# First full version of a cross-attention plus top-2 MoE layer in raw Bass: five hand-synchronised engine programs with split-fp32r projections, linear attention and routed experts

A Trainium2 kernel in raw Bass, reviewed for correctness before it was run.

## The reference

~~~python
import numpy as np
import jax
import jax.numpy as jnp
def _softmax(x, axis=-1):
    return jax.nn.softmax(x, axis=axis)
def _gelu(x):
    return jax.nn.gelu(x, approximate=True)
def _silu(x):
    return jax.nn.silu(x)
def _sigmoid(x):
    return jax.nn.sigmoid(x)
def _layernorm(x, axis=-1, eps=1e-05):
    m = jnp.mean(x, axis=axis, keepdims=True)
    v = jnp.var(x, axis=axis, keepdims=True)
    return (x - m) / jnp.sqrt(v + eps)
def _scatter_add(tgt, idx, src, axis=0):
    return tgt.at[idx].add(src)
def _segment_sum(src, seg, n):
    return jax.ops.segment_sum(src, seg, n)
kernel_name = 'mk_xattn_ffn_d1_seqx_r4_b990bf'
def setup_inputs(seed: int=0):
    np.random.seed(seed)
    _w = jnp.asarray
    def _rec_inputs():
        import jax
        import jax.numpy as jnp
        _rk = jax.random.key(seed)
        x = -0.000125 + 0.9999 * jax.random.normal(jax.random.fold_in(_rk, 1), (4, 512, 512), jnp.float32)
        _lenS = 512 - jax.random.randint(jax.random.fold_in(_rk, 7), (4,), 0, max(1, 512 // 4) + 1, jnp.int32)
        _lenS2 = 1024 - jax.random.randint(jax.random.fold_in(_rk, 8), (4,), 0, max(1, 1024 // 4) + 1, jnp.int32)
        _ctx_2048P = jax.random.normal(jax.random.fold_in(_rk, 11), (4, 16, 512), jnp.float32)
        _ctx_2048c = jax.random.dirichlet(jax.random.fold_in(_rk, 511), 0.3 * jnp.ones((16,), jnp.float32), (4, 1024))
        _ctx_2048t = jnp.einsum('bsk,bkd->bsd', _ctx_2048c, _ctx_2048P)
        _ctx_2048t = _ctx_2048t * jax.lax.rsqrt(jnp.mean(jnp.square(_ctx_2048t)) + 1e-12) * 0.953939
        ctx_2048 = -1.52775e-05 + 0.999936 * (_ctx_2048t + 0.3 * jax.random.normal(jax.random.fold_in(_rk, 611), (4, 1024, 512), jnp.float32))
        return (x, ctx_2048)
    x, ctx_2048 = _rec_inputs()
    def _L0_xattn_setup():
        import jax, jax.numpy as jnp
        import numpy as np
        EPS = 1e-06
        NUM_HEADS = 16
        def _feature_map(x):
            return jnp.where(x > 0, x + 1.0, jnp.exp(x))
        key = jax.random.key(seed)
        ks = jax.random.split(key, 7)
        B, L, S, D = (4, 1024, 1024, 512)
        sc = 1.0 / np.sqrt(D)
        return {'query': jax.random.normal(ks[0], (B, L, D), jnp.float32), 'kv': jax.random.normal(ks[1], (B, S, D), jnp.float32), 'Wq': jax.random.normal(ks[2], (D, D), jnp.float32) * sc, 'Wg': jax.random.normal(ks[3], (D, D), jnp.float32) * sc, 'bg': jnp.ones((D,), jnp.float32), 'Wkv': jax.random.normal(ks[4], (2 * D, D), jnp.float32) * sc, 'Wo': jax.random.normal(ks[5], (D, D), jnp.float32) * sc}
    _L0_xattn_all = _L0_xattn_setup()
    _L0_xattn_in = {k: v for k, v in _L0_xattn_all.items() if k in ('Wq', 'Wg', 'bg', 'Wkv', 'Wo')}
    del _L0_xattn_all
    def _L0_ffn_setup():
        import jax, jax.numpy as jnp
        import numpy as np
        K_TOP = 2
        key = jax.random.key(seed)
        k0, k1, k2 = jax.random.split(key, 3)
        B, S, D, E, F = (4, 512, 512, 8, 512)
        x = jax.random.normal(k0, (B, S, D), dtype=jnp.float32)
        Wr = jax.random.normal(k1, (D, E), dtype=jnp.float32) * 0.02
        We = jax.random.normal(k2, (E, D, F), dtype=jnp.float32) * 0.02
        be = jnp.zeros((E, F), dtype=jnp.float32)
        return {'x': x, 'Wr': Wr, 'We': We, 'be': be}
    _L0_ffn_all = _L0_ffn_setup()
    _L0_ffn_in = {k: v for k, v in _L0_ffn_all.items() if k in ('Wr', 'We', 'be')}
    del _L0_ffn_all
    return {'x': x, 'ctx_2048': ctx_2048, 'L0_xattn_Wq': _L0_xattn_in['Wq'], 'L0_xattn_Wg': _L0_xattn_in['Wg'], 'L0_xattn_bg': _L0_xattn_in['bg'], 'L0_xattn_Wkv': _L0_xattn_in['Wkv'], 'L0_xattn_Wo': _L0_xattn_in['Wo'], 'L0_ffn_Wr': _L0_ffn_in['Wr'], 'L0_ffn_We': _L0_ffn_in['We'], 'L0_ffn_be': _L0_ffn_in['be']}
def reference(x, ctx_2048, L0_xattn_Wq, L0_xattn_Wg, L0_xattn_bg, L0_xattn_Wkv, L0_xattn_Wo, L0_ffn_Wr, L0_ffn_We, L0_ffn_be):
    import jax
    import jax.numpy as jnp
    def _L0_xattn_ref(query, kv, Wq, Wg, bg, Wkv, Wo):
        import jax, jax.numpy as jnp
        import numpy as np
        EPS = 1e-06
        NUM_HEADS = 16
        def _feature_map(x):
            return jnp.where(x > 0, x + 1.0, jnp.exp(x))
        B, L, D = query.shape
        S = kv.shape[1]
        H = NUM_HEADS
        hd = D // H
        q = query @ Wq.T
        gate = jax.nn.sigmoid(query @ Wg.T + bg)
        kvp = kv @ Wkv.T
        k, v = jnp.split(kvp, 2, axis=-1)
        q = _feature_map(q.reshape(B, L, H, hd).transpose(0, 2, 1, 3))
        k = _feature_map(k.reshape(B, S, H, hd).transpose(0, 2, 1, 3))
        v = v.reshape(B, S, H, hd).transpose(0, 2, 1, 3)
        kv_summary = jnp.einsum('bhsd,bhse->bhde', k, v)
        k_sum = k.sum(axis=-2)
        z = 1.0 / (jnp.einsum('bhld,bhd->bhl', q, k_sum)[..., None] + EPS)
        attn = jnp.einsum('bhld,bhde->bhle', q, kv_summary) * z
        attn = attn.transpose(0, 2, 1, 3).reshape(B, L, D)
        out = attn * gate @ Wo.T
        return out
    def _L0_ffn_ref(x, Wr, We, be):
        import jax, jax.numpy as jnp
        import numpy as np
        K_TOP = 2
        logits = jnp.einsum('bsd,de->bse', x, Wr)
        w, sel = jax.lax.top_k(logits, K_TOP)
        w = jax.nn.softmax(w, axis=-1)
        E = We.shape[0]
        gate = jnp.einsum('bsk,bske->bse', w, jax.nn.one_hot(sel, E, dtype=w.dtype))
        out = jnp.zeros(x.shape[:2] + (We.shape[2],), dtype=x.dtype)
        for e in range(E):
            out = out + gate[..., e:e + 1] * (jnp.einsum('bsd,df->bsf', x, We[e]) + be[e])
        return out
    x = x + _L0_xattn_ref(_layernorm(x, axis=-1), ctx_2048, L0_xattn_Wq, L0_xattn_Wg, L0_xattn_bg, L0_xattn_Wkv, L0_xattn_Wo)
    x = x + _L0_ffn_ref(_layernorm(x, axis=-1), L0_ffn_Wr, L0_ffn_We, L0_ffn_be)
    return x
_drawn_inputs = setup_inputs
def setup_inputs(seed=0):
    import zlib
    import numpy as np
    out = dict(_drawn_inputs(seed))
    spreads = {'L0_xattn_bg': (1.0, 0.2), 'L0_ffn_be': (0.0, 0.1)}
    factors = {}
    for name, (base, spread) in spreads.items():
        noise = np.random.default_rng([zlib.crc32(name.encode()), seed]).standard_normal(out[name].shape)
        drawn = base * np.exp(spread * noise) if base else spread * noise
        out[name] = jnp.asarray(drawn.astype(out[name].dtype))
    for name, factor in factors.items():
        out[name] = (out[name] * factor).astype(out[name].dtype)
    return out
~~~

## The kernel

A first version; none has passed the check yet.

The kernel computes gated linear cross-attention and a top-2 mixture of experts for four batches. Each engine has its own instruction stream inside a per-batch loop, and every hand-over goes through a counting semaphore; most targets inside that loop come from `nth(name, b, i)`. Projections split operands into an fp32r high part and remainder and use three matmuls per K tile. Context transposes, layer norm of x and the K/V projections are interleaved, so that x is transposed while the last context tiles are still being projected.

~~~python
from contextlib import ExitStack
import concourse.bass as bass
from concourse import mybir
F32 = mybir.dt.float32
F32R = mybir.dt.float32r
U32 = mybir.dt.uint32
ALU = mybir.AluOpType
ACT = mybir.ActivationFunctionType
P = 128
HEADS = 16
ATTN_EPS = 1e-6
NORM_EPS = 1e-5
def xattn_moe_kernel(nc, x, ctx_in, wq, wg, bg, wkv, wo, wr, we, be, out):
    B, L, D = x.shape
    S = ctx_in.shape[1]
    E = we.shape[0]
    KT = D // P
    ST = S // P
    TT = L // P
    G = D // P
    HG = HEADS // G
    HD = D // HEADS
    CW = P + HG
    assert L == D == 512 and S % (2 * P) == 0 and E == 8
    with ExitStack() as stack:
        def sb(name, shape, dt=F32):
            return stack.enter_context(nc.sbuf_tensor(name, shape, dt))
        def sem(name):
            return stack.enter_context(nc.semaphore(name))
        wraw = sb("wraw", [P, 2, 4, D])
        w_hi = sb("w_hi", [P, 5, KT, D], F32R)
        w_lo = sb("w_lo", [P, 5, KT, D], F32R)
        WK, WV, WQ, WG, WO = range(5)
        wr_sb = sb("wr_sb", [P, KT, E])
        bias_raw = sb("bias_raw", [64, D])
        bias = sb("bias", [64, D], F32R)
        pick = sb("pick", [64, 1 + E, P], F32R)
        ident = sb("ident", [P, P])
        mask = sb("mask", [P, CW])
        iota8 = sb("iota8", [P, E])
        mhalf = sb("mhalf", [P, TT])
        ctx_raw = sb("ctx_raw", [P, 2, 2, D])
        ctxT_hi = sb("ctxT_hi", [P, 2, KT, P], F32R)
        ctxT_lo = sb("ctxT_lo", [P, 2, KT, P], F32R)
        expk = sb("expk", [P, 2, D])
        khat = sb("khat", [P, 2, D])
        vones = sb("vones", [P, 2, G, CW])
        kvbd = sb("kvbd", [P, G, CW])
        x_raw = sb("x_raw", [P, TT, D])
        xn = sb("xn", [P, 2, D])
        xT_hi = sb("xT_hi", [P, KT, L], F32R)
        xT_lo = sb("xT_lo", [P, KT, L], F32R)
        expq = expk
        qhat = sb("qhat", [P, G, L])
        gate = sb("gate", [P, TT, D])
        pick_raw = gate[0:64, :, :].rearrange("p t d -> p (t d)")[:, 0:(1 + E) * P].rearrange("p (n c) -> p n c", n=1 + E)
        num = sb("num", [P, 2, D])
        ag = sb("ag", [P, 2, D])
        agT_hi = sb("agT_hi", [P, 2, KT, P], F32R)
        agT_lo = sb("agT_lo", [P, 2, KT, P], F32R)
        x2 = sb("x2", [P, TT, D])
        x2n = xn
        x2T = qhat[:, :, :].rearrange("p t (k c) -> p t k c", k=KT)
        stats = sb("stats", [P, 6])
        mv = sb("mv", [P, 2, TT, 2])
        rstd = sb("rstd", [P, 2, TT])
        den = sb("den", [P, 2, HEADS])
        z = sb("z", [P, 2, HEADS])
        route = sb("route", [P, 64])
        routei = sb("routei", [P, 8], U32)
        egate = sb("egate", [P, TT, E])
        tp = [stack.enter_context(nc.psum_tensor(f"tp{i}", [P, KT, P], F32)) for i in range(2)]
        pj = [stack.enter_context(nc.psum_tensor(f"pj{i}", [P, D], F32)) for i in range(4)]
        kvp = [stack.enter_context(nc.psum_tensor(f"kvp{i}", [P, 2, CW], F32)) for i in range(2)]
        w_loaded = [sem(f"w_loaded{i}") for i in range(2)]
        small_loaded = sem("small_loaded")
        x_loaded = sem("x_loaded")
        ctx_loaded = [sem(f"ctx_loaded{i}") for i in range(2)]
        we_loaded = [sem(f"we_loaded{i}") for i in range(2)]
        stored = sem("stored")
        consts = sem("consts")
        turned, hi_done, lo_done = sem("turned"), sem("hi_done"), sem("lo_done")
        k_done, v_done, kv_done = sem("k_done"), sem("v_done"), sem("kv_done")
        q_done, g_done, at_done = sem("q_done"), sem("g_done"), sem("at_done")
        wo_done, logit_done, moe_done = sem("wo_done"), sem("logit_done"), sem("moe_done")
        expk_done, mink_done, khat_done, v_copied = sem("expk_done"), sem("mink_done"), sem("khat_done"), sem("v_copied")
        kvbd_done = sem("kvbd_done")
        expq_done, minq_done, qhat_done, gate_done = sem("expq_done"), sem("minq_done"), sem("qhat_done"), sem("gate_done")
        mean_done, xn_done = sem("mean_done"), sem("xn_done")
        num_done, ag_done = sem("num_done"), sem("ag_done")
        x2_done, mean2_done, x2n_done = sem("x2_done"), sem("mean2_done"), sem("x2n_done")
        logit_copied, gap_done, gap_exp = sem("logit_copied"), sem("gap_done"), sem("gap_exp")
        egate_done = sem("egate_done")
        acc_done = sem("acc_done")
        dve_step, pool_step = sem("dve_step"), sem("pool_step")
        UNITS = ST + 3 * TT
        PER = {
            "turned": UNITS, "hi": UNITS, "lo": UNITS, "k": ST, "v": ST, "kv": 1, "q": G, "g": TT,
            "at": TT, "wo": TT, "logit": TT, "moe": E * TT, "expk": ST, "mink": ST, "khat": ST,
            "v_copied": ST, "kvbd": 1, "expq": G, "minq": G, "qhat": G, "gate": TT, "mean": 1, "xn": TT,
            "num": TT, "ag": TT, "x2": TT, "mean2": TT, "x2n": TT, "logit_copied": TT, "gap": TT,
            "gap_exp": TT, "egate": TT, "acc": E * TT,
        }
        SEMS = {
            "turned": turned, "hi": hi_done, "lo": lo_done, "k": k_done, "v": v_done, "kv": kv_done,
            "q": q_done, "g": g_done, "at": at_done, "wo": wo_done, "logit": logit_done, "moe": moe_done,
            "expk": expk_done, "mink": mink_done, "khat": khat_done, "v_copied": v_copied,
            "kvbd": kvbd_done, "expq": expq_done, "minq": minq_done, "qhat": qhat_done,
            "gate": gate_done, "mean": mean_done, "xn": xn_done, "num": num_done, "ag": ag_done,
            "x2": x2_done, "mean2": mean2_done, "x2n": x2n_done, "logit_copied": logit_copied,
            "gap": gap_done, "gap_exp": gap_exp, "egate": egate_done, "acc": acc_done,
        }
        def nth(name, b, i):
            return (b + 1) * PER[name] + i + 1
        USES = []
        for i in range(ST):
            USES += [("khat", i), ("v_copied", i)]
        USES += [("qhat", g) for g in range(G)]
        USES += [("gate", t) for t in range(TT)]
        for t in range(TT):
            USES += [("num", t), ("num", t)]
        USES += [("x2", t) for t in range(TT)]
        USES += [("logit_copied", t) for t in range(TT)]
        USES += [("acc", i) for i in range(E * TT)]
        assert len(USES) % 4 == 0
        FIRST_Q, FIRST_G = 2 * ST, 2 * ST + G
        FIRST_AT = FIRST_G + TT
        FIRST_WO = FIRST_AT + 2 * TT
        FIRST_LOGIT = FIRST_WO + TT
        FIRST_MOE = FIRST_LOGIT + TT
        X0, AG0, Z0 = ST, ST + TT, ST + 2 * TT
        block = stack.enter_context(nc.Block())
        @block.sync
        def _(sp):
            srcs = [wkv[0:D, :], wkv[D:2 * D, :], wq, wg, wo]
            for n, src in enumerate(srcs):
                if n >= 2:
                    sp.wait_ge(lo_done, KT * (n - 1))
                sp.dma_start(wraw[:, n % 2, :, :], src.rearrange("(a p) d -> p a d", p=P)).then_inc(w_loaded[n % 2], 16)
                if n == 0:
                    sp.dma_start(wr_sb[:, :, :], wr.rearrange("(k p) e -> p k e", p=P)).then_inc(small_loaded, 16)
                    sp.wait_ge(consts, 1)
                    for row in (0, 32):
                        sp.dma_start(bias_raw[row:row + 1, :], bg.rearrange("(a d) -> a d", a=1)).then_inc(small_loaded, 16)
                        sp.dma_start(bias_raw[row + 1:row + 1 + E, :], be).then_inc(small_loaded, 16)
            sp.wait_ge(lo_done, 5 * KT)
            with sp.Fori(0, B) as b:
                sp.wait_ge(x2_done, nth("x2", b, -1))
                sp.dma_start(x_raw[:, :, :], x[b, :, :].rearrange("(t p) d -> p t d", p=P)).then_inc(x_loaded, 16)
                for j in range(ST // 2):
                    sp.wait_ge(lo_done, nth("lo", b, 2 * j - 3) if j >= 2 else nth("lo", b, -1))
                    sp.dma_start(ctx_raw[:, j % 2, :, :],
                                 ctx_in[b, 2 * j * P:(2 * j + 2) * P, :].rearrange("(t p) d -> p t d", p=P)).then_inc(ctx_loaded[j % 2], 16)
                for e in range(E):
                    sp.wait_ge(moe_done, nth("moe", b, (e - 1) * TT - 1))
                    sp.dma_start(wraw[:, e % 2, :, :], we[e, :, :].rearrange("(k p) f -> p k f", p=P)).then_inc(we_loaded[e % 2], 16)
                for t in range(TT):
                    sp.wait_ge(acc_done, nth("acc", b, (E - 1) * TT + t))
                    sp.dma_start(out[b, t * P:(t + 1) * P, :], x2[:, t, :]).then_inc(stored, 16)
            sp.wait_ge(stored, 16 * B * TT)
        @block.gpsimd
        def _(pool):
            for name in ("mink", "minq", "xn", "x2n", "ag"):
                pool.sem_inc(SEMS[name], PER[name])
            nc.gpsimd.memset(bias_raw[:, :], 0.0).then_inc(consts, 1)
            nc.gpsimd.memset(ident[:, :], 0.0).then_inc(pool_step, 1)
            nc.gpsimd.memset(mask[:, :], 1.0).then_inc(pool_step, 1)
            nc.gpsimd.memset(pick_raw[:, :, :], 0.0).then_inc(pool_step, 1)
            nc.gpsimd.memset(mhalf[:, :], -0.5).then_inc(pool_step, 1)
            nc.gpsimd.memset(vones[:, :, :, P:CW], 1.0).then_inc(consts, 1)
            nc.gpsimd.iota(iota8[:, :], pattern=[[1, E]], base=0, channel_multiplier=0,
                           allow_small_or_imprecise_dtypes=True).then_inc(consts, 1)
            pool.wait_ge(pool_step, 4)
            for row in (0, 32):
                nc.gpsimd.affine_select(out=pick_raw[:, :, :], in_=pick_raw[:, :, :], compare_op=ALU.not_equal, fill=1.0,
                                        base=-row, pattern=[[-1, 1 + E], [0, P]], channel_multiplier=1).then_inc(pool_step, 1)
                pool.wait_ge(pool_step, 5 + row // 32)
            nc.gpsimd.tensor_copy(pick[:, :, :], pick_raw[:, :, :]).then_inc(consts, 1)
            nc.gpsimd.affine_select(out=ident[:, :], in_=ident[:, :], compare_op=ALU.not_equal, fill=1.0,
                                    base=0, pattern=[[-1, P]], channel_multiplier=1).then_inc(consts, 1)
            m4 = mask[:, 0:P].rearrange("p (h e) -> p h e", h=HG)
            for n, (ap, pat) in enumerate(((m4, [[-HD, HG], [0, HD]]), (mask[:, P:CW], [[-HD, HG]]))):
                nc.gpsimd.affine_select(out=ap, in_=ap, compare_op=ALU.is_ge, fill=0.0, base=0,
                                        pattern=pat, channel_multiplier=1).then_inc(pool_step, 1)
                pool.wait_ge(pool_step, 7 + 2 * n)
                nc.gpsimd.affine_select(out=ap, in_=ap, compare_op=ALU.is_ge, fill=0.0, base=HD - 1,
                                        pattern=[[-s, c] for s, c in pat], channel_multiplier=-1).then_inc(pool_step, 1)
                pool.wait_ge(pool_step, 8 + 2 * n)
            nc.gpsimd.memset(rstd[:, :, :], 0.0).then_inc(consts, 1)
            STEPS = 2 + 2 * TT
            base = 10
            with pool.Fori(0, B) as b:
                def rsqrt(slot, t0, nt, k):
                    nc.gpsimd.tensor_scalar(rstd[:, slot, t0:t0 + nt], mv[:, slot, t0:t0 + nt, 1], NORM_EPS, None,
                                            ALU.add).then_inc(pool_step, 1)
                    pool.wait_ge(pool_step, b * STEPS + base + k + 1)
                    nc.gpsimd.tensor_tensor(rstd[:, slot, t0:t0 + nt], rstd[:, slot, t0:t0 + nt], mhalf[:, 0:nt],
                                            ALU.pow).then_inc(pool_step, 1)
                    pool.wait_ge(pool_step, b * STEPS + base + k + 2)
                def min_k(i):
                    pool.wait_ge(expk_done, nth("expk", b, i))
                    nc.gpsimd.tensor_scalar(expk[:, i % 2, :], expk[:, i % 2, :], 1.0, None, ALU.min).then_inc(mink_done, 1)
                def norm_x(t):
                    pool.wait_ge(turned, nth("turned", b, X0 + t - 2 if t >= 2 else -1))
                    nc.gpsimd.tensor_scalar(xn[:, t % 2, :], x_raw[:, t, :], mv[:, 0, t, 0:1], rstd[:, 0, t:t + 1],
                                            ALU.subtract, ALU.mult).then_inc(xn_done, 1)
                for i in range(ST):
                    min_k(i)
                    if i == 3:
                        pool.wait_ge(mean_done, nth("mean", b, 0))
                        rsqrt(0, 0, TT, 0)
                    if i in (4, 5):
                        norm_x(i - 4)
                norm_x(2)
                norm_x(3)
                for g in range(G):
                    pool.wait_ge(expq_done, nth("expq", b, g))
                    nc.gpsimd.tensor_scalar(expq[:, g % 2, :], expq[:, g % 2, :], 1.0, None, ALU.min).then_inc(minq_done, 1)
                for t in range(TT):
                    pool.wait_ge(num_done, nth("num", b, t))
                    pool.wait_ge(gate_done, nth("gate", b, t))
                    pool.wait_ge(turned, nth("turned", b, AG0 + t - 2 if t >= 2 else -1))
                    nc.gpsimd.tensor_tensor(ag[:, t % 2, :], num[:, t % 2, :], gate[:, t, :], ALU.mult).then_inc(ag_done, 1)
                for t in range(TT):
                    pool.wait_ge(mean2_done, nth("mean2", b, t))
                    rsqrt(1, t, 1, 2 + 2 * t)
                    pool.wait_ge(turned, nth("turned", b, Z0 + t - 2 if t >= 2 else -1))
                    nc.gpsimd.tensor_scalar(x2n[:, t % 2, :], x2[:, t, :], mv[:, 1, t, 0:1], rstd[:, 1, t:t + 1],
                                            ALU.subtract, ALU.mult).then_inc(x2n_done, 1)
        @block.scalar
        def _(act):
            for name in ("hi", "expk", "v_copied", "expq", "gate", "gap_exp"):
                if name != "hi":
                    act.sem_inc(SEMS[name], PER[name])
            for n in range(5):
                for k in range(KT):
                    act.wait_ge(turned, n * KT + k + 1)
                    nc.scalar.copy(w_hi[:, n, k, :], tp[(n * KT + k) % 2][:, :, :].rearrange("p a c -> p (a c)")).then_inc(hi_done, 1)
            with act.Fori(0, B) as b:
                def high(u, dst):
                    act.wait_ge(turned, nth("turned", b, u))
                    nc.scalar.copy(dst, tp[u % 2][:, :, :]).then_inc(hi_done, 1)
                def high_c(i):
                    act.wait_ge(v_done, nth("v", b, i - 2))
                    high(i, ctxT_hi[:, i % 2, :, :])
                def high_x(t):
                    high(X0 + t, xT_hi[:, :, t * P:(t + 1) * P])
                for i in range(ST):
                    if i == 0:
                        high_c(0)
                    if i + 1 < ST:
                        high_c(i + 1)
                    if i == ST - 2:
                        high_x(0)
                    if i == ST - 1:
                        high_x(1)
                        high_x(2)
                    act.wait_ge(k_done, nth("k", b, i))
                    act.wait_ge(khat_done, nth("khat", b, i - 2)) if i >= 2 else act.wait_ge(qhat_done, nth("qhat", b, i - 2))
                    nc.scalar.activation(expk[:, i % 2, :], pj[(2 * i) % 4][:, :], ACT.Exp).then_inc(expk_done, 1)
                    act.wait_ge(v_done, nth("v", b, i))
                    if i >= 2:
                        act.wait_ge(kv_done, b * ST + i - 1)
                    nc.scalar.copy(vones[:, i % 2, :, 0:P], pj[(2 * i + 1) % 4][:, :].rearrange("p (g c) -> p g c", g=G)).then_inc(v_copied, 1)
                high_x(3)
                for g in range(G):
                    act.wait_ge(q_done, nth("q", b, g))
                    act.wait_ge(qhat_done, nth("qhat", b, g - 2)) if g >= 2 else act.wait_ge(khat_done, nth("khat", b, ST + g - 2))
                    nc.scalar.activation(expq[:, g % 2, :], pj[(FIRST_Q + g) % 4][:, :], ACT.Exp).then_inc(expq_done, 1)
                for t in range(TT):
                    act.wait_ge(g_done, nth("g", b, t))
                    nc.scalar.activation(gate[:, t, :], pj[(FIRST_G + t) % 4][:, :], ACT.Sigmoid).then_inc(gate_done, 1)
                for t in range(TT):
                    act.wait_ge(wo_done, nth("wo", b, t - 2))
                    high(AG0 + t, agT_hi[:, t % 2, :, :])
                for t in range(TT):
                    high(Z0 + t, x2T[:, t, :, :])
                    act.wait_ge(gap_done, nth("gap", b, t))
                    nc.scalar.activation(route[:, 17:18], route[:, 16:17], ACT.Exp).then_inc(gap_exp, 1)
        @block.vector
        def _(dve):
            for name in ("khat", "kvbd", "qhat", "mean", "num", "x2", "mean2", "logit_copied", "gap", "egate", "acc"):
                dve.sem_inc(SEMS[name], PER[name])
            for n in range(5):
                for k in range(KT):
                    dve.wait_ge(hi_done, n * KT + k + 1)
                    nc.vector.tensor_tensor(w_lo[:, n, k, :], tp[(n * KT + k) % 2][:, :, :].rearrange("p a c -> p (a c)"),
                                            w_hi[:, n, k, :].bitcast(F32), ALU.subtract).then_inc(lo_done, 1)
            dve.wait_ge(small_loaded, 80)
            dve.wait_ge(consts, 1)
            nc.vector.tensor_copy(bias[:, :], bias_raw[:, :]).then_inc(dve_step, 1)
            dve.wait_ge(dve_step, 1)
            nc.vector.tensor_tensor(bias[32:64, :], bias_raw[32:64, :], bias[32:64, :].bitcast(F32),
                                    ALU.subtract).then_inc(consts, 1)
            STEPS_Q = 2 * TT + 2 * TT + 2 * TT + 8 * TT
            base = 1
            with dve.Fori(0, B) as b:
                count = [0]
                def link(ins):
                    count[0] += 1
                    ins.then_inc(dve_step, 1)
                    dve.wait_ge(dve_step, b * STEPS_Q + base + count[0])
                def low(u, dst, hi):
                    dve.wait_ge(hi_done, nth("hi", b, u))
                    nc.vector.tensor_tensor(dst, tp[u % 2][:, :, :], hi.bitcast(F32), ALU.subtract).then_inc(lo_done, 1)
                def low_c(i):
                    low(i, ctxT_lo[:, i % 2, :, :], ctxT_hi[:, i % 2, :, :])
                def low_x(t):
                    low(X0 + t, xT_lo[:, :, t * P:(t + 1) * P], xT_hi[:, :, t * P:(t + 1) * P])
                def stats_x(t):
                    if t == 0:
                        dve.wait_ge(x_loaded, b * 16 + 16)
                        dve.wait_ge(xn_done, nth("xn", b, -1))
                    link(nc.vector.bn_stats(stats[:, :], x_raw[:, t, :]))
                    agg = nc.vector.bn_aggr(mv[:, 0, t, :], stats[:, :])
                    if t < TT - 1:
                        link(agg)
                    else:
                        agg.then_inc(mean_done, 1)
                for i in range(ST):
                    if i == 0:
                        low_c(0)
                    if i + 1 < ST:
                        low_c(i + 1)
                    if i == ST - 2:
                        low_x(0)
                    if i == ST - 1:
                        low_x(1)
                        low_x(2)
                    dve.wait_ge(mink_done, nth("mink", b, i))
                    if i >= 2:
                        dve.wait_ge(kv_done, b * ST + i - 1)
                    nc.vector.scalar_tensor_tensor(khat[:, i % 2, :], pj[(2 * i) % 4][:, :], 1.0, expk[:, i % 2, :],
                                                   ALU.add, ALU.max).then_inc(khat_done, 1)
                    if i < TT:
                        stats_x(i)
                low_x(3)
                dve.wait_ge(kv_done, b * ST + ST)
                for h in range(2):
                    m = mask[:, :].rearrange("p (a c) -> p a c", a=1).broadcast_to((P, 2, CW))
                    last = nc.vector.tensor_tensor(kvbd[:, 2 * h:2 * h + 2, :], kvp[h][:, :, :], m, ALU.mult)
                last.then_inc(kvbd_done, 1)
                for g in range(G):
                    dve.wait_ge(minq_done, nth("minq", b, g))
                    nc.vector.scalar_tensor_tensor(qhat[:, g, :], pj[(FIRST_Q + g) % 4][:, :], 1.0, expq[:, g % 2, :],
                                                   ALU.add, ALU.max).then_inc(qhat_done, 1)
                def attend(t):
                    dve.wait_ge(at_done, nth("at", b, t))
                    for h in range(2):
                        last = nc.vector.tensor_scalar(
                            den[:, t % 2, 8 * h:8 * h + 8].rearrange("p (g c) -> p g c", g=2),
                            pj[(FIRST_AT + 2 * t + h) % 4][:, 0:2 * CW].rearrange("p (g c) -> p g c", g=2)[:, :, P:CW],
                            ATTN_EPS, None, ALU.add)
                    link(last)
                    link(nc.vector.reciprocal(z[:, t % 2, :], den[:, t % 2, :]))
                    dve.wait_ge(ag_done, nth("ag", b, t - 2))
                    for h in range(2):
                        for g in range(2):
                            zz = z[:, t % 2, 8 * h + 4 * g:8 * h + 4 * g + 4].rearrange("p (c a) -> p c a", a=1)
                            last = nc.vector.tensor_tensor(
                                num[:, t % 2, (2 * h + g) * P:(2 * h + g + 1) * P].rearrange("p (c e) -> p c e", c=HG),
                                pj[(FIRST_AT + 2 * t + h) % 4][:, g * CW:g * CW + P].rearrange("p (c e) -> p c e", c=HG),
                                zz.broadcast_to((P, HG, HD)), ALU.mult)
                    last.then_inc(num_done, 1)
                def low_a(t):
                    low(AG0 + t, agT_lo[:, t % 2, :, :], agT_hi[:, t % 2, :, :])
                def residual(t):
                    dve.wait_ge(wo_done, nth("wo", b, t))
                    nc.vector.tensor_tensor(x2[:, t, :], pj[(FIRST_WO + t) % 4][:, :], x_raw[:, t, :], ALU.add).then_inc(x2_done, 1)
                    dve.wait_ge(x2_done, nth("x2", b, t))
                    link(nc.vector.bn_stats(stats[:, :], x2[:, t, :]))
                    nc.vector.bn_aggr(mv[:, 1, t, :], stats[:, :]).then_inc(mean2_done, 1)
                    dve.wait_ge(mean2_done, nth("mean2", b, t))
                attend(0)
                attend(1)
                low_a(0)
                attend(2)
                low_a(1)
                attend(3)
                dve.wait_ge(stored, b * 16 * TT + 0) if False else None
                residual(0)
                low_a(2)
                residual(1)
                low_a(3)
                residual(2)
                residual(3)
                def router(t):
                    lg, top, gap, ex = route[:, 0:8], route[:, 8:16], route[:, 16:17], route[:, 17:18]
                    tot, w1, w2, idf, one = route[:, 18:19], route[:, 19:20], route[:, 20:21], route[:, 24:32], route[:, 32:40]
                    dve.wait_ge(logit_done, nth("logit", b, t))
                    nc.vector.tensor_copy(lg, pj[(FIRST_LOGIT + t) % 4][:, 0:E]).then_inc(logit_copied, 1)
                    dve.wait_ge(logit_copied, nth("logit_copied", b, t))
                    link(nc.vector.max(top, lg))
                    nc.vector.tensor_tensor(gap, top[:, 1:2], top[:, 0:1], ALU.subtract).then_inc(gap_done, 1)
                    link(nc.vector.max_index(routei[:, :], top, lg))
                    link(nc.vector.tensor_copy(idf, routei[:, :]))
                    dve.wait_ge(gap_exp, nth("gap_exp", b, t))
                    link(nc.vector.tensor_scalar(tot, ex, 1.0, None, ALU.add))
                    link(nc.vector.reciprocal(w1, tot))
                    link(nc.vector.tensor_tensor(w2, ex, w1, ALU.mult))
                    link(nc.vector.tensor_scalar(one, iota8[:, :], idf[:, 1:2], w2, ALU.is_equal, ALU.mult))
                    link(nc.vector.tensor_scalar(egate[:, t, :], iota8[:, :], idf[:, 0:1], w1, ALU.is_equal, ALU.mult))
                    nc.vector.tensor_tensor(egate[:, t, :], egate[:, t, :], one, ALU.add).then_inc(egate_done, 1)
                    dve.wait_ge(egate_done, nth("egate", b, t))
                for t in range(TT):
                    dve.wait_ge(lo_done, nth("lo", b, Z0 + t - 1))
                    dve.wait_ge(hi_done, nth("hi", b, Z0 + t))
                    dve.sem_inc(lo_done, 1)
                    router(t)
                for e in range(E):
                    for t in range(TT):
                        n = e * TT + t
                        dve.wait_ge(moe_done, nth("moe", b, n))
                        if e == 0:
                            dve.wait_ge(x2n_done, nth("x2n", b, t))
                        else:
                            dve.wait_ge(acc_done, nth("acc", b, n - TT))
                        nc.vector.scalar_tensor_tensor(x2[:, t, :], pj[(FIRST_MOE + n) % 4][:, :], egate[:, t, e:e + 1],
                                                       x2[:, t, :], ALU.mult, ALU.add).then_inc(acc_done, 1)
                dve.wait_ge(stored, b * 16 * TT + 16 * TT)
                assert count[0] <= STEPS_Q
                for _ in range(STEPS_Q - count[0]):
                    dve.sem_inc(dve_step, 1)
        @block.tensor
        def _(pe):
            for name in ("k", "v", "q", "g", "at", "wo", "logit", "moe"):
                pe.sem_inc(SEMS[name], PER[name])
            pe.wait_ge(consts, 6)
            for n in range(5):
                pe.wait_ge(w_loaded[n % 2], 16 * (n // 2 + 1))
                for k in range(KT):
                    u = n * KT + k
                    if u >= 2:
                        pe.wait_ge(lo_done, u - 1)
                    for a in range(4):
                        last = nc.tensor.transpose(tp[u % 2][:, a, :], wraw[:, n % 2, a, k * P:(k + 1) * P], ident[:, :])
                    last.then_inc(turned, 1)
            pe.wait_ge(consts, 7)
            with pe.Fori(0, B) as b:
                def free(n):
                    name, i = USES[n - 4]
                    pe.wait_ge(SEMS[name], nth(name, b, i if n >= 4 else i - PER[name]))
                def turn(u, src):
                    pe.wait_ge(lo_done, nth("lo", b, u - 2))
                    for k in range(KT):
                        last = nc.tensor.transpose(tp[u % 2][:, k, :], src[:, k * P:(k + 1) * P], ident[:, :])
                    last.then_inc(turned, 1)
                def three(out_ap, s_hi, s_lo, m_hi, m_lo, bias_row=None):
                    for k in range(KT):
                        nc.tensor.matmul(out_ap, s_hi(k), m_hi(k), start=(k == 0), stop=False)
                        nc.tensor.matmul(out_ap, s_hi(k), m_lo(k), start=False, stop=False)
                        last = nc.tensor.matmul(out_ap, s_lo(k), m_hi(k), start=False, stop=(k == KT - 1 and bias_row is None))
                    if bias_row is not None:
                        last = nc.tensor.matmul(out_ap, pick[:, bias_row, :], bias[:, :], start=False, stop=True)
                    return last
                def turn_c(i):
                    pe.wait_ge(ctx_loaded[(i // 2) % 2], b * 32 + 16 * (i // 4 + 1))
                    turn(i, ctx_raw[:, (i // 2) % 2, i % 2, :])
                def turn_x(t):
                    pe.wait_ge(xn_done, nth("xn", b, t))
                    turn(X0 + t, xn[:, t % 2, :])
                def kv_project(i):
                    pe.wait_ge(lo_done, nth("lo", b, i))
                    for j, (w, done) in enumerate(((WK, k_done), (WV, v_done))):
                        free(2 * i + j)
                        three(pj[(2 * i + j) % 4][:, :], lambda k: ctxT_hi[:, i % 2, k, :], lambda k: ctxT_lo[:, i % 2, k, :],
                              lambda k: w_hi[:, w, k, :], lambda k: w_lo[:, w, k, :]).then_inc(done, 1)
                def kv_sum(i):
                    pe.wait_ge(khat_done, nth("khat", b, i))
                    pe.wait_ge(v_copied, nth("v_copied", b, i))
                    if i == 0:
                        pe.wait_ge(kvbd_done, nth("kvbd", b, -1))
                    for g in range(G):
                        last = nc.tensor.matmul(kvp[g // 2][:, g % 2, :], khat[:, i % 2, g * P:(g + 1) * P], vones[:, i % 2, g, :],
                                                start=(i == 0 and g % 2 == 0), stop=(i == ST - 1), skip_group_check=True)
                    last.then_inc(kv_done, 1)
                for i in range(ST):
                    if i == 0:
                        turn_c(0)
                    if i + 1 < ST:
                        turn_c(i + 1)
                    if i == ST - 2:
                        turn_x(0)
                    if i == ST - 1:
                        turn_x(1)
                        turn_x(2)
                    kv_project(i)
                    if i >= 1:
                        kv_sum(i - 1)
                turn_x(3)
                kv_sum(ST - 1)
                pe.wait_ge(lo_done, nth("lo", b, X0 + TT - 1))
                for g in range(G):
                    free(FIRST_Q + g)
                    three(pj[(FIRST_Q + g) % 4][:, :], lambda k: w_hi[:, WQ, k, g * P:(g + 1) * P], lambda k: w_lo[:, WQ, k, g * P:(g + 1) * P],
                          lambda k: xT_hi[:, k, :], lambda k: xT_lo[:, k, :]).then_inc(q_done, 1)
                for t in range(TT):
                    free(FIRST_G + t)
                    three(pj[(FIRST_G + t) % 4][:, :], lambda k: xT_hi[:, k, t * P:(t + 1) * P], lambda k: xT_lo[:, k, t * P:(t + 1) * P],
                          lambda k: w_hi[:, WG, k, :], lambda k: w_lo[:, WG, k, :], bias_row=0).then_inc(g_done, 1)
                def attend(t):
                    if t == 0:
                        pe.wait_ge(kvbd_done, nth("kvbd", b, 0))
                        pe.wait_ge(qhat_done, nth("qhat", b, G - 1))
                    for h in range(2):
                        free(FIRST_AT + 2 * t + h)
                        for g in range(2 * h, 2 * h + 2):
                            last = nc.tensor.matmul(pj[(FIRST_AT + 2 * t + h) % 4][:, (g % 2) * CW:(g % 2 + 1) * CW],
                                                    qhat[:, g, t * P:(t + 1) * P], kvbd[:, g, :], start=True, stop=True,
                                                    skip_group_check=True)
                    last.then_inc(at_done, 1)
                def turn_a(t):
                    pe.wait_ge(ag_done, nth("ag", b, t))
                    turn(AG0 + t, ag[:, t % 2, :])
                def project_out(t):
                    pe.wait_ge(lo_done, nth("lo", b, AG0 + t))
                    free(FIRST_WO + t)
                    three(pj[(FIRST_WO + t) % 4][:, :], lambda k: agT_hi[:, t % 2, k, :], lambda k: agT_lo[:, t % 2, k, :],
                          lambda k: w_hi[:, WO, k, :], lambda k: w_lo[:, WO, k, :]).then_inc(wo_done, 1)
                attend(0)
                attend(1)
                turn_a(0)
                attend(2)
                turn_a(1)
                attend(3)
                project_out(0)
                turn_a(2)
                project_out(1)
                turn_a(3)
                project_out(2)
                project_out(3)
                for t in range(TT):
                    pe.wait_ge(x2n_done, nth("x2n", b, t))
                    turn(Z0 + t, x2n[:, t % 2, :])
                    pe.wait_ge(hi_done, nth("hi", b, Z0 + t))
                    free(FIRST_LOGIT + t)
                    for k in range(KT):
                        last = nc.tensor.matmul(pj[(FIRST_LOGIT + t) % 4][:, 0:E], x2T[:, t, k, :], wr_sb[:, k, :],
                                                start=(k == 0), stop=(k == KT - 1))
                    last.then_inc(logit_done, 1)
                for e in range(E):
                    pe.wait_ge(we_loaded[e % 2], b * 16 * (E // 2) + 16 * (e // 2 + 1))
                    for t in range(TT):
                        n = e * TT + t
                        free(FIRST_MOE + n)
                        for k in range(KT):
                            nc.tensor.matmul(pj[(FIRST_MOE + n) % 4][:, :], x2T[:, t, k, :], wraw[:, e % 2, k, :], start=(k == 0), stop=False)
                        nc.tensor.matmul(pj[(FIRST_MOE + n) % 4][:, :], pick[:, 1 + e, :], bias[:, :], start=False, stop=True).then_inc(moe_done, 1)
_INS = ["x", "ctx_2048", "L0_xattn_Wq", "L0_xattn_Wg", "L0_xattn_bg", "L0_xattn_Wkv", "L0_xattn_Wo",
        "L0_ffn_Wr", "L0_ffn_We", "L0_ffn_be"]
_OUTS = [((4, 512, 512), "float32")]
def kernel(**inputs):
    import numpy as _np
    import concourse.bacc as _bacc
    from concourse import mybir as _mybir
    from concourse.bass_utils import run_bass_kernel_spmd as _run
    nc = _bacc.Bacc("TRN2", target_bir_lowering=False, num_devices=1)
    arrays, args = {}, []
    for name in _INS:
        a = _np.ascontiguousarray(inputs[name])
        arrays[f"in_{name}_dram"] = a
        args.append(nc.dram_tensor(f"in_{name}_dram", a.shape, _mybir.dt.from_np(a.dtype), kind="ExternalInput").ap())
    for i, (shape, dtype) in enumerate(_OUTS):
        dt = _mybir.dt.from_np(_np.dtype(dtype))
        args.append(nc.dram_tensor(f"out_{i}_dram", shape, dt, kind="ExternalOutput").ap())
    xattn_moe_kernel(nc, *args)
    r = _run(nc, [arrays], core_ids=[0])
    got = tuple(r.results[0][f"out_{i}_dram"] for i in range(len(_OUTS)))
    return got[0]
~~~

## The check

The check is the build for the chip, then a run in the instruction-level simulator with its race detector on. The run must end, and the outputs must be finite and agree with the reference within bounds. The ways it can end:

A. it passes
B. a data race: two accesses to the same memory (SBUF, PSUM or DRAM) that nothing orders, a PSUM bank conflict among them
C. a semaphore race: a wait that different increments can meet, or an increment or clear that is not ordered with a wait and can change what the wait sees
D. deadlock or hang: instructions wait on each other for ever, whether the build finds the cycle, the simulator stops, or the run times out
E. NaN or inf turns up in an output or on the way
F. wrong values: finite, but they differ from the reference by more than the check allows
G. a read of memory that was never written or still holds another tile's data, or an access out of bounds
H. the build refuses the kernel: no space, an operand or instruction that the hardware rules do not allow, or a check of the builder such as low-precision accumulation
I. the chip stops the program with an error

## The review, before the run

**Semaphore baseline.** `nth` assumes each counter starts at `PER`. The `sem_inc` lists cover every name except `turned`, `hi` and `lo`, which reach 20 = `UNITS` in the weight phase, and `kv`, whose waits use `b * ST + ...` directly. `consts` has two incrementing engines. The DVE increment (the 7th) can only follow PE's wait for 6, because DVE's weight loop depends on PE. Safe.

**DMA reuse.**
- `wraw` reload waits `KT * (n - 1)`, then `moe` index `(e - 1) * TT - 1`. Both cover the last reader.
- `ctx_raw` reload waits `lo` 2j-3, the last turn of that half.
- `x_raw` waits for all of the previous batch's `x2`. `stored` is waited as a batch total.

**PSUM.** `USES` has 72 entries, a multiple of 4, and each `free(n)` names the last reader of bank n-4. `tp[u % 2]` is rewritten only after `lo` u-2. `kvp` starts only at `i == 0 and g % 2 == 0`; clearing the bits lets the second column group overwrite. This assumes that each `kvp` tensor gets its own bank.

**SBUF.** The sum is about 209.6 kB per partition, under the usable space of about 208 KiB.

**Same-engine chains.** `link` uses 51 of 56 DVE steps and pads the rest. Pool takes 10 steps per batch. Both match their waits.

**Numerics.** `max(x+1, min(exp x, 1))` is the feature map. Mask, pick rows 0/32 and the two-way softmax are right. Epsilons match.

**Cross-engine order at the end of the context phase (least trust).** Take b = 0, i = 7.

- PE runs `turn_x(1)`, `turn_x(2)`, then `kv_project(7)`. `turn_x(2)` first executes `pe.wait_ge(xn_done, nth("xn", b, t))`, which is xn_done ≥ 4 + 3 = 7.
- Pool issues `norm_x` inside the loop only for `if i in (4, 5): norm_x(i - 4)`, so t = 0 and 1. That takes `xn_done` from 4 to 6. `norm_x(2)` stands after the loop, behind `min_k(6)` and `min_k(7)`.
- `min_k(7)` waits `expk_done` ≥ 8 + 8 = 16. After i = 6 the value is 15.
- ACT produces that increment with the Exp of i = 7, after `act.wait_ge(k_done, nth("k", b, i))`, which is k_done ≥ 16. The value is 15 until PE finishes the K half of `kv_project(7)`.
- `kv_project(7)` follows `turn_x(2)` in PE's stream.

The cycle is PE `turn_x(2)` → Pool `norm_x(2)` → Pool `min_k(7)` → ACT Exp 7 → PE `kv_project(7)` → PE `turn_x(2)`. Each stream is in order at its waits, and no other instruction raises `xn_done`, `expk_done` or `k_done`, so timing cannot break it.

ACT closes a second loop. At i = 7 it runs `high_x(2)` before its K wait, needing `turned` ≥ 31 with 30 reached. DVE stops at `low_x(2)` with `hi_done` at 30 of 31. SP stops at the load for e = 2, needing `moe_done` 36 with 32.

The steps before this do make progress. `turn_x(0)` at i = 6 needs only Pool past `min_k(4)`. `turn_x(1)` needs Pool past `min_k(5)`. The `mean` wait at i = 3 needs `khat` 3, whose `mink` 3 is already issued. So the first batch reaches i = 7 and stops.

**Before that point.** No unordered pair was found in the weight phase or in i = 0..6. What could come first is a build refusal, with Pool `pow` in `tensor_tensor`, fp32r outputs on Pool and `kvp` bank placement as the candidates. Nothing shown forbids the first two.

Moving `norm_x(2)` ahead of `min_k(7)`, or `turn_x(2)` behind `kv_project(7)` together with the matching ACT and DVE moves, would remove the cycle.

Chances: A 2%, B 3%, C 2%, D 82%, E 1%, F 2%, G 1%, H 6%, I 1%.

Forecast: D

## The result

The version deadlocked.

~~~text
DeadlockException: Deadlock detected!
simulate(): machine quiescent with 8 timeline(s) still parked — deadlock:
  core 0 I-123: parked on SemWait { wait: SyncWait { sync_type: semaphore, id: 121, ant_name: Some("moe_done"), wait_mode: sem_ge_reg, wait_value: None, wait_reg: Some("SP_tmp_120") }, receive_overhead_ns: 0 }
  core 0 I-1796: parked on SemWait { wait: SyncWait { sync_type: semaphore, id: 132, ant_name: Some("xn_done"), wait_mode: sem_ge_reg, wait_value: None, wait_reg: Some("PE_tmp_1792") }, receive_overhead_ns: 12 }
  core 0 I-270: parked on SemWait { wait: SyncWait { sync_type: semaphore, id: 122, ant_name: Some("expk_done"), wait_mode: sem_ge_reg, wait_value: None, wait_reg: Some("Pool_tmp_267") }, receive_overhead_ns: 35 }
  core 0 I-272: parked on DeviceAcquire { device: Engine { engine: Pool, component: WAIT_STAGE }, role: OTHER, parts: DeviceParts { mask: 65535, mode: 0 } }
  core 0 I-548: parked on SemWait { wait: SyncWait { sync_type: semaphore, id: 110, ant_name: Some("turned"), wait_mode: sem_ge_reg, wait_value: None, wait_reg: Some("Activation_tmp_545") }, receive_overhead_ns: 8 }
  core 0 I-550: parked on DeviceAcquire { device: Engine { engine: Activation, component: WAIT_STAGE }, role: OTHER, parts: DeviceParts { mask: 65535, mode: 0 } }
  core 0 I-833: parked on SemWait { wait: SyncWait { sync_type: semaphore, id: 111, ant_name: Some("hi_done"), wait_mode: sem_ge_reg, wait_value: None, wait_reg: Some("DVE_tmp_830") }, receive_overhead_ns: 7 }
  core 0 I-835: parked on DeviceAcquire { device: Engine { engine: DVE, component: WAIT_STAGE }, role: OTHER, parts: DeviceParts { mask: 65535, mode: 0 } }
  Core 0: ACT waits for PE, PE waits for PL, PL waits for ACT.
  The program has branches, so an instruction said to be still to come may never run.
  Core 0: ACT is stuck at I-548 (TensorCopy, kernel.py:242): turned (Sem110) is 30 and must be >= 31. PE I-1465 (Matmult, kernel.py:446) adds 1 on each pass of its loop, and PE is stuck in that loop at I-1796; 19 more instructions would add to it.
  Core 0: PE is stuck at I-1796 (RegisterAlu, just before kernel.py:446): xn_done (Sem132) is 6 and must be >= 7. PL I-256 (TensorScalarPtr, kernel.py:205) adds 1 on each pass of its loop, and PL is stuck in that loop at I-270; 3 more instructions would add to it.
  Core 0: PL is stuck at I-270 (TensorScalarPtr, kernel.py:202): expk_done (Sem122) is 15 and must be >= 16. ACT I-445 (Activation, kernel.py:260) adds 1 on each pass of its loop, and ACT is stuck in that loop at I-548; 7 more instructions would add to it.
[cut]
~~~

## The repair

A later version passed the same check. Against the failing version:

~~~diff
--- before.py
+++ after.py
@@ -209,10 +209,13 @@
                     if i == 3:
                         pool.wait_ge(mean_done, nth("mean", b, 0))
                         rsqrt(0, 0, TT, 0)
-                    if i in (4, 5):
-                        norm_x(i - 4)
-                norm_x(2)
-                norm_x(3)
+                    if i == ST - 4:
+                        norm_x(0)
+                    if i == ST - 3:
+                        norm_x(1)
+                        norm_x(2)
+                    if i == ST - 2:
+                        norm_x(3)
                 for g in range(G):
                     pool.wait_ge(expq_done, nth("expq", b, g))
                     nc.gpsimd.tensor_scalar(expq[:, g % 2, :], expq[:, g % 2, :], 1.0, None, ALU.min).then_inc(minq_done, 1)
~~~

## Why

**Code order first.** At trip i = 7 of the context loop (`ST` = 8), three streams each place a wait before the increment that another stream needs.

- PE, under `if i == ST - 1:`, runs `turn_x(1)` and `turn_x(2)`. Only then comes `kv_project(i)`. The wait in `turn_x(2)` is `pe.wait_ge(xn_done, nth("xn", b, t))`.
- Pool runs `min_k(i)` on every trip and `norm_x(i - 4)` only `if i in (4, 5):`. So `min_k(7)`, the loop's last, stands before `norm_x(2)`, which comes after the loop.
- ACT, under `if i == ST - 1:`, runs `high_x(1)` and `high_x(2)`. Only then come its `k_done` wait and the Exp that raises `expk_done`.

**The arithmetic, b = 0.**

- `turned` starts the batch at 20, from the 20 weight turns. Eight context turns and x turns 0 and 1 bring it to 30. `high_x(2)` is unit 10 and asks for 20 + 10 + 1 = 31.
- `xn_done` starts at 4. `norm_x(0)` and `norm_x(1)` bring it to 6. `turn_x(2)` asks for 4 + 2 + 1 = 7.
- `expk_done` starts at 8. Trips 0 to 6 bring it to 15. `min_k(7)` asks for 8 + 7 + 1 = 16.

These are the tool's three pairs: "turned (Sem110) is 30 and must be >= 31", "xn_done (Sem132) is 6 and must be >= 7", "expk_done (Sem122) is 15 and must be >= 16". The targets belong to b = 0, so the first batch stops.

**The circle.** ACT at `high_x(2)` waits for PE's `turn_x(2)`. PE, inside `turn_x(2)`, waits for Pool's `norm_x(2)`. Pool, at `min_k(7)` ahead of `norm_x(2)`, waits for ACT's Exp of trip 7, which stands behind `high_x(2)`. This is "ACT waits for PE, PE waits for PL, PL waits for ACT." DVE, parked on `hi_done`, and SP, parked on `moe_done`, are outside the circle.

A second circle shares two of these edges. Exp 7 also needs `k_done` from `kv_project(7)`, which stands behind `turn_x(2)`. Moving `high_x(2)` alone would therefore leave a deadlock (not run).

**The repair.** It changes only Pool's order. The line that cures is `norm_x(2)` under `if i == ST - 3:`, trip 5. Pool now raises `xn_done` to 7 before it reaches `min_k(6)` and `min_k(7)`, so `turn_x(2)` can go on.

The new position makes no new circle. `norm_x(2)` still waits for `turned` ≥ 29, the end of `turn_x(0)`, because it rewrites the same half of `xn`. PE runs `turn_x(0)` on trip 6, ahead of `kv_project(6)`. It needs `norm_x(0)` from trip 4 and `lo_done` of unit 6, and nothing that follows `norm_x(2)` on Pool.

Moving `norm_x(3)` to trip 6 is safe in the same way: it waits for `turned` ≥ 30 from `turn_x(1)`, which precedes `kv_project(7)`. By reading, the cure does not need it, since PE's `turn_x(3)` already stands behind `kv_project(7)`. Moving `norm_x(2)` alone is not run. `ST - 4` and `ST - 3` are 4 and 5, so `norm_x(0)` and `norm_x(1)` keep their trips.

The repair removes the circular order; no wait was weakened, and the changed version passed the same check. No run of the parts separates the two moves, and the message is cut after the third stuck engine.

## On a chip

Yes, the chip would hang too: the three streams wait on semaphores that only instructions behind one another's waits can raise, whatever the timing. This rests on the code's order and on the Trainium skill's "Debugging Trainium Hangs", which names an unsatisfiable set of semaphore waits as a usual cause of a kernel hang; no chip run is shown.

## The review in hindsight

The review was right, and the forecast letter matched. The deciding step was laying Pool's order beside PE's: `norm_x(2)` stands after the loop "behind `min_k(6)` and `min_k(7)`", while `turn_x(2)` stands ahead of `kv_project(7)`. The counts 6 of 7, 15 of 16 and 30 of 31 agree with the tool.

One point is of order, not an error, since both circles are in the code. The chain given first sends the circle through ACT's `k_done` wait at trip 7. ACT never gets there, because `high_x(2)` precedes it. The review said so itself in its next paragraph, where it called that a second loop; the second loop is the one the tool reports. Leading with it would have named ACT's parked instruction first.

Its first suggested change, `norm_x(2)` ahead of `min_k(7)`, is what the repair does, one trip earlier than is needed by reading (the later place is not run). Its worries about a build refusal did not come true: the simulator ran, and the repaired version keeps those lines and passes.

## What to carry to other kernels

When work for a later phase is interleaved into the last trips of a pipelined loop, write the order of each engine's stream side by side for those trips. For every wait, check that the matching increment does not stand behind another wait that needs, directly or through other streams, something later in the waiter's own stream. Correct counts do not rule this out: the repair kept every target, and by reading the circle came from the position of one producer call relative to the loop's last trip.
